# A change to a kernel

A Trainium2 kernel in Tile for eight cores. Each change is traced through the code before it is run; then its result is given, and at the end why.

## The inputs

From the reference program:

~~~python
kernel_name = 'mk_adj_resnorm_d2_adj_r2_90cfc2'
~~~

The reference program's inputs, by name, type and shape, before any split over the cores:

~~~text
x: bfloat16 [4096, 128]
adj: bfloat16 [4096, 4096]
L0_gnn_x2: bfloat16 [4096, 128]
L0_gnn_eps1: bfloat16 [1]
L0_gnn_eps2: bfloat16 [1]
L0_gnn_W1: bfloat16 [3, 128, 128]
L0_gnn_b1: bfloat16 [3, 128]
L0_gnn_W2: bfloat16 [3, 128, 128]
L0_gnn_b2: bfloat16 [3, 128]
L0_gnn_Wm: bfloat16 [128, 256]
L0_gnn_bm: bfloat16 [128]
L1_gnn_gcn_w: bfloat16 [128, 128]
L1_gnn_gcn_b: bfloat16 [128]
L1_gnn_ln_g: bfloat16 [128]
L1_gnn_ln_b: bfloat16 [128]
L1_gnn_w_in: bfloat16 [128, 512]
L1_gnn_conv_w: bfloat16 [256, 4]
L1_gnn_conv_b: bfloat16 [256]
L1_gnn_w_xp: bfloat16 [256, 40]
L1_gnn_w_dt: bfloat16 [8, 256]
L1_gnn_b_dt: bfloat16 [256]
L1_gnn_A_log: bfloat16 [256, 16]
L1_gnn_D_skip: bfloat16 [256]
L1_gnn_w_out: bfloat16 [256, 128]
~~~

## The kernel

This version passes the check below.

~~~python
from contextlib import ExitStack
import concourse.bass as bass
from concourse import mybir
from concourse.masks import make_identity
BF = mybir.dt.bfloat16
F32 = mybir.dt.float32
AF = mybir.ActivationFunctionType
ALU = mybir.AluOpType
GROUP = [list(range(8))]
N = 4096
KB = 32
NS = 2
W = 259
OD, EV = 2, 131
EPS = 1e-5
def input_shard_spec():
    return {}
def kernel(tc, ins, outs):
    nc = tc.nc
    out = outs[0]
    pid_s = nc.sync.partition_id()
    pid_v = nc.vector.partition_id()
    pid_g = nc.gpsimd.partition_id()
    ET = mybir.EngineType
    with (
        tc.tile_pool(name="cst", bufs=1) as cst,
        tc.tile_pool(name="big", bufs=1) as big,
        tc.tile_pool(name="wk", bufs=2) as wk,
        tc.tile_pool(name="ps", bufs=1, space=bass.MemoryType.PSUM) as ps,
        ExitStack() as late,
        tc.manual_schedule(engines={ET.PE, ET.Activation, ET.DVE, ET.Pool, ET.SP}),
    ):
        early = ExitStack()
        st1 = early.enter_context(tc.tile_pool(name="st1", bufs=1))
        ps1 = early.enter_context(tc.tile_pool(name="ps1", bufs=1, space=bass.MemoryType.PSUM))
        def mm(o, l, r, st=True, sp=True):
            nc.tensor.matmul(o, l, r, start=st, stop=sp)
        nc.scalar.preload_act_table_set("natural_log_exp_and_others")
        adj = ins["adj"]
        adj_v = adj[:, :].rearrange("(b p two) k -> b two p k", p=128, two=2)
        adj_n = [st1.tile([128, N], BF, name="adjn", bufs=4) for _ in range(2 * NS)]
        def load_adj(i, pieces):
            w = N // pieces
            for c in range(pieces):
                nc.sync.dma_start(
                    out=adj_n[i][:, c * w:(c + 1) * w],
                    in_=adj_v[bass.ds(pid_s + (i // 2) * 8, 1), i % 2, :, c * w:(c + 1) * w].rearrange("u p k -> (u p) k"),
                )
        xk = st1.tile([128, 16, 2, 128], BF, name="xk")
        x2k = st1.tile([128, 16, 2, 128], BF, name="x2k")
        halo = st1.tile([6, N], BF, name="halo")
        def load_x(t, name):
            v = ins[name][:, :].rearrange("(b p two) f -> p b two f", p=128, two=2)
            for c in range(2):
                nc.sync.dma_start(out=t[:, 8 * c:8 * c + 8], in_=v[:, 8 * c:8 * c + 8])
        load_adj(0, 4)
        load_x(xk, "x")
        load_adj(1, 4)
        load_x(x2k, "L0_gnn_x2")
        load_adj(2, 2)
        load_adj(3, 2)
        wrap = nc.sync.snap((pid_s * 256 + (N - 3)) % N)
        nc.sync.dma_start(out=halo[0:3, :], in_=adj[bass.ds(wrap, 3), :])
        nc.sync.dma_start(out=halo[3:6, :], in_=adj[bass.ds(pid_s * 256 + 2045, 3), :])
        ident = cst.tile([128, 128], BF, name="ident")
        make_identity(nc, ident[:])
        gd = nc.gpsimd.dma_start
        w_nat = cst.tile([128, 8, 128], BF, name="w_nat")
        for t, name in enumerate(("L0_gnn_W1", "L0_gnn_W2")):
            gd(out=w_nat[:, 3 * t:3 * t + 3, :], in_=ins[name][:, :, :].rearrange("l o f -> o l f"))
        gd(out=w_nat[:, 6:8, :], in_=ins["L0_gnn_Wm"][:, :].rearrange("o (t f) -> o t f", t=2))
        bcol_b = cst.tile([128, 9], BF, name="bcol_b")
        for t, name in enumerate(("L0_gnn_eps1", "L0_gnn_eps2")):
            gd(out=bcol_b[:, 6 + t:7 + t], in_=ins[name][:].rearrange("(u o) -> u o", u=1).to_broadcast([128, 1]))
        for t, name in enumerate(("L0_gnn_b1", "L0_gnn_b2")):
            gd(out=bcol_b[:, 3 * t:3 * t + 3], in_=ins[name][:, :].rearrange("l o -> o l"))
        bm_b = cst.tile([128, 128], BF, name="bm_b")
        gd(out=bm_b[:], in_=ins["L0_gnn_bm"][:].rearrange("(u o) -> u o", u=1).to_broadcast([128, 128]))
        gd(out=bcol_b[:, 8:9], in_=ins["L1_gnn_gcn_b"][:].rearrange("(p o) -> p o", o=1))
        OFF_CB, OFF_DT = 0, 256
        brow = cst.tile([128, 512], BF, name="brow")
        nc.vector.memset(brow[:], 0.0)
        w_xp = cst.tile([128, 2, 40], BF, name="w_xp")
        gd(out=w_xp[:], in_=ins["L1_gnn_w_xp"][:, :].rearrange("(a p) k -> p a k", p=128))
        w_in = cst.tile([128, 512], BF, name="w_in")
        gd(out=w_in[:], in_=ins["L1_gnn_w_in"][:, :])
        def late_weights():
            gd(out=cw_b[:], in_=ins["L1_gnn_conv_w"][:, :].rearrange("(a p) k -> p a k", p=128))
            gd(out=w_dt[:], in_=ins["L1_gnn_w_dt"][:, :])
            alog_v = ins["L1_gnn_A_log"][:, :].rearrange("(a c h d) n -> c (d n) a h", a=2, c=8, h=2)
            for a in range(2):
                gd(out=alog_b[:, 2 * a:2 * a + 2], in_=alog_v[bass.ds(pid_g, 1), :, a, :].rearrange("u p h -> (u p) h"))
            for o, name in ((OFF_CB, "L1_gnn_conv_b"), (OFF_DT, "L1_gnn_b_dt")):
                gd(out=brow[0:1, o:o + 256], in_=ins[name][:].rearrange("(u o) -> u o", u=1))
            gd(out=gcn_w[:], in_=ins["L1_gnn_gcn_w"][:, :])
            for t, name in enumerate(("L1_gnn_ln_g", "L1_gnn_ln_b")):
                gd(out=lng_b[:, t:t + 1], in_=ins[name][:].rearrange("(p o) -> p o", o=1))
            gd(out=dsk_b[:], in_=ins["L1_gnn_D_skip"][:].rearrange("(a p) -> p a", p=128))
            gd(out=w_out[:], in_=ins["L1_gnn_w_out"][:, :].rearrange("(a p) o -> p a o", p=128))
        cw_b = cst.tile([128, 2, 4], BF, name="cw_b")
        w_dt = cst.tile([8, 256], BF, name="w_dt")
        alog_b = cst.tile([128, 4], BF, name="alog_b")
        gcn_w = cst.tile([128, 128], BF, name="gcn_w")
        lng_b = cst.tile([128, 2], BF, name="lng_b")
        dsk_b = cst.tile([128, 2], BF, name="dsk_b")
        w_out = cst.tile([128, 2, 128], BF, name="w_out")
        ones = cst.tile([128, 256], BF, name="ones")
        nc.vector.memset(ones[:], 1.0)
        mean_m = cst.tile([128, 128], BF, name="mean_m")
        nc.vector.memset(mean_m[:], 1.0 / 128)
        eighth = cst.tile([128, 128], BF, name="eighth")
        nc.vector.memset(eighth[:], 0.125)
        epsc = cst.tile([128, 1], F32, name="epsc")
        nc.vector.memset(epsc[:], EPS)
        c40 = cst.tile([128, 1], F32, name="c40")
        nc.vector.memset(c40[:], 40.0)
        hmask = cst.tile([128, 8], F32, name="hmask")
        nc.vector.memset(hmask[:], 1.0)
        nc.vector.memset(hmask[:, 0:1], 0.0)
        states = [cst.tile([128, 2 + NS * 1024], BF, name=f"state{q}") for q in range(4)]
        for q in range(4):
            nc.vector.memset(states[q][:, 0:2], 0.0)
        cas = [cst.tile([128, 514], BF, name=f"cas{i}") for i in range(4)]
        for c in cas:
            nc.vector.memset(c[:, 0:1], 0.0)
            nc.vector.memset(c[:, 513:514], 0.0)
        xs_dt = [cst.tile([128, 8, 128], BF, name=f"xsdt{j}") for j in range(NS)]
        for t in xs_dt:
            nc.vector.memset(t[64:128].rearrange("p r m -> p (r m)"), 0.0)
        xs_du = [cst.tile([32, 8, 256], BF, name=f"xsdu{j}") for j in range(NS)]
        bcs = [cst.tile([128, 4, 8, 128], BF, name=f"bcs{j}") for j in range(NS)]
        hm = cst.tile([128, 1], F32, name="hm")
        cen_m = cst.tile([128, 128], BF, name="cen_m")
        w_t = cst.tile([128, 8, 128], BF, name="w_t")
        bcol = cst.tile([128, 9], F32, name="bcol")
        xb = cst.tile([128, NS, 2, 128], BF, name="xb")
        def setup_l0():
            nc.vector.tensor_copy(hm[:], hmask[:, bass.ds(pid_v, 1)])
            nc.vector.tensor_tensor(cen_m[:], ident[:], mean_m[:], ALU.subtract)
            pt = ps.tile([128, 8, 128], BF, name="pt", tag="c", bufs=2)
            for i in range(8):
                nc.tensor.transpose(pt[:, i, :], w_nat[:, i, :], ident[:])
            nc.scalar.copy(w_t[:], pt[:])
        def setup_cols():
            nc.vector.tensor_copy(bcol[:], bcol_b[:])
            nc.vector.tensor_scalar(bcol[:, 6:8], bcol[:, 6:8], 2.0, None, ALU.add)
        def setup_res():
            for j in range(NS):
                nc.vector.tensor_tensor(
                    xb[:, j], xk[:, bass.ds(pid_v + 8 * j, 1)].rearrange("p u two f -> p (u two) f"),
                    bm_b[:].unsqueeze(1).to_broadcast([128, 2, 128]), ALU.add)
        e0 = cst.tile([128, 4, 128], BF, name="e0")
        e1 = cst.tile([128, 4, 128], BF, name="e1")
        es = cst.tile([128, 4, 128], BF, name="es")
        rsel = cst.tile([128, 2, 4, 128], BF, name="rsel")
        a_sc = cst.tile([128, 4], F32, name="a_sc")
        mrow = cst.tile([128, W], BF, name="mrow")
        nc.vector.memset(mrow[:], 0.0)
        lnb_m = cst.tile([128, W], BF, name="lnb_m")
        lng = cst.tile([128, 2], F32, name="lng")
        dsk = cst.tile([128, 2], F32, name="dsk")
        cw = cst.tile([128, 2, 4], F32, name="cw")
        diag = cst.tile([128, 4, 2, 128], BF, name="diag")
        w_k = cst.tile([128, 4, 2, 128], BF, name="w_k")
        xdt_t = cst.tile([8, 2, 128], BF, name="xdt_t")
        w_c = cst.tile([128, 2, 256], BF, name="w_c")
        w_bc = cst.tile([128, 2, 2, 128], BF, name="w_bc")
        def setup_bc():
            for t in range(2):
                for a in range(2):
                    nc.gpsimd.tensor_copy(
                        w_bc[:, a, t, :].rearrange("p (d n) -> p d n", n=16),
                        w_xp[:, a, 8 + 16 * t:24 + 16 * t].unsqueeze(1).to_broadcast([128, 8, 16]),
                    )
        def setup_sel():
            for t, e in ((0, e0), (1, e1)):
                nc.gpsimd.tensor_copy(
                    e[:].rearrange("p (a h) (d n) -> p a (h d) n", a=2, n=16),
                    ident[:, 0:64].rearrange("p (a e c) -> p e a c", a=2, e=2)[:, t].unsqueeze(3).to_broadcast([128, 2, 16, 16]),
                )
            nc.gpsimd.tensor_add(es[:], e0[:], e1[:])
        def setup_diag():
            nc.gpsimd.tensor_copy(cw[:], cw_b[:])
            for k in range(4):
                for a in range(2):
                    nc.gpsimd.tensor_scalar(diag[:, k, a, :], ident[:], cw[:, a, k:k + 1], 0.0, ALU.mult, ALU.add)
        def setup_wk(k):
            pk = ps.tile([128, 2, 128], F32, name="pk", tag="c", bufs=2)
            for a in range(2):
                mm(pk[:, a, :], ones[:, 0:128], diag[:, k, a, :])
            nc.vector.tensor_tensor(w_k[:, k, :, :], pk[:], w_in[:, 0:256].rearrange("p (a c) -> p a c", a=2), ALU.mult)
        def setup_wc1():
            pt = ps.tile([8, 2, 128], BF, name="pt8", tag="c", bufs=2)
            for a in range(2):
                nc.tensor.transpose(pt[:, a, :], w_xp[:, a, 0:8], ident[:])
            nc.vector.tensor_copy(xdt_t[:], pt[:])
        def setup_wc2():
            pk = ps.tile([128, 2, 256], F32, name="pk2", tag="c", bufs=2)
            for a in range(2):
                mm(pk[:, a, :], xdt_t[:, a, :], w_dt[:])
            nc.scalar.copy(w_c[:], pk[:])
        def setup_rsel(t):
            pt = ps.tile([128, 4, 128], BF, name="pt", tag="t", bufs=2)
            for q in range(4):
                nc.tensor.transpose(pt[:, q, :], (e0, e1)[t][:, q, :], ident[:])
            nc.scalar.copy(rsel[:, t, :, :], pt[:])
        def setup_a():
            nc.scalar.activation(a_sc[:], alog_b[:], AF.Exp)
            nc.vector.tensor_scalar(a_sc[:], a_sc[:], -1.0, None, ALU.mult)
            nc.vector.tensor_copy(lng[:], lng_b[:])
            nc.vector.tensor_copy(dsk[:], dsk_b[:])
            for c0, c1 in ((0, OD), (EV - 1, EV)):
                nc.vector.tensor_scalar(mrow[0:1, c0:c1], hm[0:1, :].to_broadcast([1, c1 - c0]), 1e30, -1e30, ALU.mult, ALU.add)
            nc.vector.tensor_copy(lnb_m[:], lng_b[:, 1:2].to_broadcast([128, W]))
            nc.vector.tensor_scalar(lnb_m[:, 0:OD], lnb_m[:, 0:OD], hm[:], None, ALU.mult)
            nc.vector.tensor_scalar(lnb_m[:, EV - 1:EV], lnb_m[:, EV - 1:EV], hm[:], None, ALU.mult)
        adj_t = big.tile([128, KB, NS * W], BF, name="adj_t")
        x_new = cst.tile([128, NS, 2, 128], BF, name="x_new")
        x_all = big.tile([128, 16, 2, 128], BF, name="x_all")
        g_ps = [ps.tile([128, W], F32, name=f"g{j}", tag=f"g{j}") for j in range(NS)]
        axs = [ps1.tile([128, 2, 128], F32, name="ax", tag="ax", bufs=2) for i in range(4)]
        def layer_norm(srcs, dsts):
            n = len(srcs)
            mv = wk.tile([128, n, 2], F32, name="mv")
            for i, src in enumerate(srcs):
                st = wk.tile([128, 6], F32, name="st")
                nc.vector.bn_stats(st[:], src)
                nc.vector.bn_aggr(mv[:, i, :], st[:])
            yield
            lv = wk.tile([128, n, 1], F32, name="lv")
            nc.scalar.activation(lv[:], mv[:, :, 1:2], AF.Ln, bias=epsc[:])
            nc.scalar.activation(lv[:], lv[:], AF.Exp, scale=-0.5)
            yield
            for i in range(n):
                nc.vector.tensor_scalar(dsts[i], srcs[i], mv[:, i, 0:1], lv[:, i, :], ALU.subtract, ALU.mult)
        def l1_products(i, j, r0=0, r1=8):
            for r in range(r0, r1):
                b, two = (i // 2) * 8 + r, i % 2
                mm(g_ps[j][:], x_all[:, b, two, :], adj_t[:, 2 * b + two, j * W:(j + 1) * W], i == 0 and r == 0, i == 3 and r == 7)
        def tcol(i):
            return (i // 2) * W + (EV, OD)[i % 2]
        def tr(i, b):
            pt = ps.tile([128, 8, 128], BF, name="pt", tag="t", bufs=2)
            for k in range(8):
                kb = b * 8 + k
                src = adj_n[i][:, (kb // 2) * 256:(kb // 2 + 1) * 256].rearrange("p (m two) -> p two m", two=2)[:, kb % 2, :]
                nc.tensor.transpose(pt[:, k, :], src, ident[:])
            dst = adj_t[:, b * 8:(b + 1) * 8, tcol(i):tcol(i) + 128]
            if b % 2:
                nc.scalar.copy(dst, pt[:])
            else:
                nc.vector.tensor_copy(dst, pt[:])
        def prod(i, g):
            t = g // 4
            for kb in range((g % 4) * 8, (g % 4) * 8 + 8):
                mm(axs[i][:, t, :], (xk, x2k)[t][:, kb // 2, kb % 2, :], adj_t[:, kb, tcol(i):tcol(i) + 128], kb == 0, kb == KB - 1)
        def l0_chain(i):
            j, two = i // 2, i % 2
            hs = []
            for t in range(2):
                h = wk.tile([128, 128], BF, name=f"h{t}", bufs=3)
                if t == 0:
                    nc.scalar.mul(h[:], axs[i][:, t, :], bcol[:, 6:7])
                else:
                    nc.vector.tensor_scalar(h[:], axs[i][:, t, :], bcol[:, 7:8], None, ALU.mult)
                hs.append(h)
            yield
            for l in range(3):
                for t in range(2):
                    pl = ps.tile([128, 128], F32, name="pl", tag="c", bufs=2)
                    mm(pl[:], w_t[:, 3 * t + l, :], hs[t][:])
                    h = wk.tile([128, 128], BF, name=f"h{t}", bufs=3)
                    if t == 0:
                        nc.scalar.activation(h[:], pl[:], AF.Relu, bias=bcol[:, 3 * t + l:3 * t + l + 1])
                    else:
                        nc.vector.tensor_scalar(h[:], pl[:], bcol[:, 3 * t + l:3 * t + l + 1], 0.0, ALU.add, ALU.max)
                    hs[t] = h
                yield
            pl = ps.tile([128, 128], F32, name="pl", tag="c", bufs=2)
            mm(pl[:], ident[:], xb[:, j, two, :], True, False)
            for t in range(2):
                mm(pl[:], hs[t][:], w_t[:, 6 + t, :], False, t == 1)
            yield from layer_norm([pl[:]], [x_new[:, j, two, :]])
            dst = x_all[:, j * 8:(j + 1) * 8, two, :]
            with tc.collective(replica_groups=GROUP, shared_outs=[dst], sems=1) as cc:
                (sem,) = cc.sems
                inc = cc.remote_dma_broadcast_einops(dst, x_new[:, j, two, :], remote_sem=sem, repeat="R p f -> S p R f")
                cc.wait_inc(sem, inc, acquire=[dst])
            yield
        def halo_cols():
            pt = ps.tile([128, KB, 6], BF, name="pth", tag="t", bufs=2)
            for kb in range(KB):
                src = halo[:, (kb // 2) * 256:(kb // 2 + 1) * 256].rearrange("p (m two) -> p two m", two=2)[:, kb % 2, :]
                nc.tensor.transpose(pt[:, kb, :], src, ident[0:6, 0:6])
            for j in range(NS):
                nc.vector.tensor_copy(adj_t[:, :, j * W:j * W + 1], pt[:, :, 3 * j:3 * j + 1])
                nc.vector.tensor_copy(adj_t[:, :, j * W + 1:j * W + 2], pt[:, :, 3 * j + 2:3 * j + 3])
                nc.vector.tensor_copy(adj_t[:, :, j * W + EV - 1:j * W + EV], pt[:, :, 3 * j + 1:3 * j + 2])
        late_weights()
        setup_sel()
        setup_bc()
        setup_diag()
        for b in range(4):
            tr(0, b)
        setup_l0()
        for g in range(4):
            prod(0, g)
        tr(1, 0)
        tr(1, 1)
        prod(1, 0)
        tr(1, 2)
        prod(1, 1)
        tr(1, 3)
        prod(1, 2)
        prod(1, 3)
        for g in range(4, 8):
            prod(0, g)
        setup_cols()
        c0, c1, c2, c3 = (l0_chain(i) for i in range(4))
        next(c0)
        for g in range(4):
            prod(1, 4 + g)
            tr(2, g)
            next(c0)
            if g == 1:
                setup_res()
        next(c1)
        prod(2, 0)
        next(c0)
        prod(2, 1)
        tr(3, 0)
        next(c1)
        next(c0)
        prod(2, 2)
        tr(3, 1)
        next(c1)
        prod(2, 3)
        prod(2, 4)
        tr(3, 2)
        next(c1)
        prod(2, 5)
        tr(3, 3)
        next(c1)
        prod(2, 6)
        next(c1)
        prod(2, 7)
        next(c1)
        next(c2)
        halo_cols()
        prod(3, 0)
        prod(3, 1)
        next(c2)
        prod(3, 2)
        next(c2)
        prod(3, 3)
        next(c2)
        prod(3, 4)
        next(c2)
        prod(3, 5)
        next(c2)
        prod(3, 6)
        next(c2)
        prod(3, 7)
        next(c3)
        l1_products(0, 0, 0, 4)
        next(c3)
        l1_products(0, 0, 4, 8)
        next(c3)
        l1_products(0, 1, 0, 4)
        next(c3)
        l1_products(0, 1, 4, 8)
        next(c3)
        l1_products(1, 0, 0, 4)
        next(c3)
        l1_products(1, 0, 4, 8)
        next(c3)
        l1_products(1, 1)
        for k in range(4):
            setup_wk(k)
        setup_wc1()
        setup_a()
        l1_products(2, 0)
        setup_wc2()
        setup_rsel(0)
        setup_rsel(1)
        l1_products(3, 0)
        early.close()
        sc = late.enter_context(tc.tile_pool(name="sc", bufs=2, reuse_waits="tile"))
        ps2 = late.enter_context(tc.tile_pool(name="ps2", bufs=1, space=bass.MemoryType.PSUM, reuse_waits="tile"))
        zg = cst.tile([128, NS, 2, 2, 128], BF, name="zg")
        skip = cst.tile([128, NS, 2, 2, 128], BF, name="skip")
        kept = {}
        def chain(j):
            def pst(shape, name, tag=None):
                return ps.tile(shape, F32, name=name, tag=tag or ("c", "t")[j], bufs=1 if tag else 2)
            gt = wk.tile([128, W], BF, name="gt")
            nc.scalar.copy(gt[:], g_ps[j][:])
            yield
            ph = pst([128, W], "ph")
            if j == 0:
                mm(ph[:], ones[:, 0:128], mrow[:], True, False)
            mm(ph[:], gcn_w[:], gt[:], j == 1, True)
            hr = wk.tile([128, W], BF, name="hr")
            nc.scalar.activation(hr[:], ph[:], AF.Relu, bias=bcol[:, 8:9])
            yield
            pc = pst([128, W], "pc")
            mm(pc[:], cen_m[:], hr[:])
            sq = wk.tile([128, W], BF, name="sq")
            nc.scalar.activation(sq[:], pc[:], AF.Square)
            yield
            pv = pst([128, W], "pv")
            mm(pv[:], mean_m[:], sq[:])
            rs = wk.tile([128, W], F32, name="rsw")
            nc.scalar.activation(rs[:], pv[:], AF.Ln, bias=epsc[:])
            nc.scalar.activation(rs[:], rs[:], AF.Exp, scale=-0.5)
            yield
            hn = wk.tile([128, W], BF, name="hn")
            nc.vector.tensor_tensor(hn[:], pc[:], rs[:], ALU.mult)
            h = wk.tile([128, W], BF, name="hln")
            if j == 0:
                nc.vector.scalar_tensor_tensor(h[:], hn[:], lng[:, 0:1], lnb_m[:], ALU.mult, ALU.add)
            else:
                nc.vector.tensor_scalar(h[:], hn[:], lng[:, 0:1], lng[:, 1:2], ALU.mult, ALU.add)
            yield
            taps = ((OD - 2, EV - 1, OD - 1, EV), (EV - 1, OD - 1, EV, OD))
            ev = wk.tile([128, 2, 256], F32, name="ev")
            u = wk.tile([128, 2, 2, 128], BF, name="u")
            uf = u[:].rearrange("p a e m -> p a (e m)")
            pxs = []
            for a in range(2):
                px = pst([128, 2, 128], "px")
                pxf = px[:].rearrange("p e m -> p (e m)")
                mm(pxf, brow[:, OFF_CB + a * 128:OFF_CB + (a + 1) * 128], ones[:, 0:256], True, False)
                for e in range(2):
                    for k in range(4):
                        mm(px[:, e, :], w_k[:, k, a, :], h[:, taps[e][k]:taps[e][k] + 128], False, e == 1 and k == 3)
                nc.vector.tensor_scalar(ev[:, a, :], pxf, -40.0, None, ALU.max)
                pxs.append(pxf)
            yield
            for a in range(2):
                nc.scalar.activation(ev[:, a, :], ev[:, a, :], AF.Exp, scale=-1.0)
            for a in range(2):
                nc.scalar.activation(ev[:, a, :], ev[:, a, :], AF.Ln, bias=1.0)
            for a in range(2):
                nc.scalar.activation(ev[:, a, :], ev[:, a, :], AF.Exp, scale=-1.0)
                nc.vector.tensor_tensor(uf[:, a, :], pxs[a], ev[:, a, :], ALU.mult)
            yield
            pd = pst([128, 2, 256], "pd")
            pbc = pst([128, 2, 256], "pbc")
            for o in range(2):
                mm(pd[:, o, :], brow[:, OFF_DT + o * 128:OFF_DT + (o + 1) * 128], ones[:, 0:256], True, False)
                for a in range(2):
                    mm(pd[:, o, :], w_c[:, a, o * 128:(o + 1) * 128], uf[:, a, :], False, a == 1)
            for t in range(2):
                for a in range(2):
                    mm(pbc[:, t, :], w_bc[:, a, t, :], uf[:, a, :], a == 0, a == 1)
            bcb = wk.tile([128, 4, 128], BF, name="bcb")
            nc.vector.tensor_copy(bcb[:], pbc[:].rearrange("p t (e m) -> p (t e) m", e=2))
            yield
            av = wk.tile([128, 2, 256], F32, name="av")
            nc.scalar.activation(av[:], pd[:], AF.Abs)
            nc.scalar.activation(av[:], av[:], AF.Exp, scale=-1.0)
            nc.scalar.activation(av[:], av[:], AF.Ln, bias=1.0)
            yield
            sdt = wk.tile([128, 2, 2, 128], BF, name="sdt")
            nc.vector.scalar_tensor_tensor(sdt[:].rearrange("p a e m -> p a (e m)"), pd[:], 0.0, av[:], ALU.max, ALU.add)
            sdu = wk.tile([128, 2, 2, 128], BF, name="sdu")
            nc.vector.tensor_tensor(sdu[:], sdt[:], u[:], ALU.mult)
            kept[j] = (h, u, bcb, sdu, sdt)
            yield
        def exchange(j):
            h, u, bcb, sdu, sdt = kept[j]
            dt_d, du_d = xs_dt[j][0:64, :, :], xs_du[j][:]
            b_d, c_d = bcs[j][:, 0:2], bcs[j][:, 2:4]
            with tc.collective(replica_groups=GROUP, shared_outs=[dt_d, du_d, b_d, c_d], sems=4) as cc:
                s0, s1, s2, s3 = cc.sems
                inc_b = cc.remote_dma_broadcast_einops(b_d, bcb[:, 0:2, :], remote_sem=s2, repeat="R p g m -> S p g R m")
                inc_t = cc.remote_dma_broadcast_einops(
                    dt_d, sdt[:].rearrange("p a e m -> p (a e) m"), remote_sem=s0,
                    rearrange="R (S c) g m -> S (g c) R m", sizes=dict(S=8))
                inc_u = cc.remote_dma_broadcast_einops(
                    du_d, sdu[:].rearrange("p a e m -> p a (e m)"), remote_sem=s1,
                    rearrange="R (S c) a f -> S (a c) R f", sizes=dict(S=8))
                inc_c = cc.remote_dma_broadcast_einops(c_d, bcb[:, 2:4, :], remote_sem=s3, repeat="R p g m -> S p g R m")
                cc.wait_inc(s0, inc_t, acquire=[dt_d])
                cc.wait_inc(s1, inc_u, acquire=[du_d])
                cc.wait_inc(s2, inc_b, acquire=[b_d])
                cc.wait_inc(s3, inc_c, acquire=[c_d])
        skz = cst.tile([128, NS, 2, 2, 128], BF, name="skz")
        def gate(j):
            h, u, bcb, sdu, sdt = kept[j]
            pz = ps.tile([128, 2, 2, 128], F32, name="pz", tag="c", bufs=2)
            for a in range(2):
                for e in range(2):
                    mm(pz[:, a, e, :], w_in[:, 256 + a * 128:384 + a * 128], h[:, (EV, OD)[e]:(EV, OD)[e] + 128])
            pzf = pz[:].rearrange("p a e m -> p a (e m)")
            ez = wk.tile([128, 2, 256], F32, name="ez")
            nc.scalar.activation(ez[:], pzf, AF.Relu, bias=c40[:])
            nc.scalar.activation(ez[:], ez[:], AF.Exp, scale=-1.0, bias=c40[:])
            yield
            nc.scalar.activation(ez[:], ez[:], AF.Ln, bias=1.0)
            nc.scalar.activation(ez[:], ez[:], AF.Exp, scale=-1.0)
            yield
            nc.vector.tensor_tensor(zg[:, j].rearrange("p a e m -> p a (e m)"), pzf, ez[:], ALU.mult)
            pr = wk.tile([128, 128], BF, name="pr")
            nc.gpsimd.tensor_tensor(pr[:], bcb[:, 0, :], bcb[:, 2, :], ALU.mult)
            for a in range(2):
                nc.scalar.mul(skip[:, j, a], u[:, a], dsk[:, a:a + 1])
            yield
            pcb = ps.tile([128, 128], F32, name="pcb", tag="c", bufs=2)
            mm(pcb[:], eighth[:], pr[:])
            yield
            cbs = wk.tile([128, 128], F32, name="cbs")
            nc.scalar.copy(cbs[:], pcb[:])
            yield
            tcb = wk.tile([128, 2, 128], BF, name="tcb")
            nc.gpsimd.tensor_tensor(tcb[:], sdu[:, :, 0, :], cbs[:].unsqueeze(1).to_broadcast([128, 2, 128]), ALU.mult)
            nc.gpsimd.tensor_tensor(skip[:, j, :, 0, :], skip[:, j, :, 0, :], tcb[:], ALU.add)
            yield
            nc.gpsimd.tensor_tensor(skz[:, j], skip[:, j], zg[:, j], ALU.mult)
            yield
        steps = [(j, hf, q) for j in range(NS) for hf in range(2) for q in range(4)]
        NST = len(steps)
        live = {}
        def s_dma(s):
            j, hf, q = steps[s]
            r0 = 4 * hf
            ur = sc.tile([128, 4, 2, 128], BF, name="ur", bufs=4)
            nc.sync.dma_start(
                out=ur[:].rearrange("p r e m -> p (r e m)"),
                in_=xs_du[j][8 * q:8 * q + 8, r0:r0 + 4, :].rearrange("p r f -> p (r f)").unsqueeze(1).to_broadcast([8, 16, 1024]))
            live[s] = dict(ur=ur)
        def s_exp(s):
            j, hf, q = steps[s]
            d = live[s]
            xf = xs_dt[j][:, 4 * hf:4 * hf + 4, :].rearrange("p r m -> p (r m)")
            pa = ps2.tile([128, 2, 512], F32, name="pa")
            mm(pa[:, 0, :], e0[:, q, :], xf)
            mm(pa[:, 1, :], e1[:, q, :], xf)
            psm = ps.tile([128, 512], F32, name="psm", tag="g0")
            mm(psm[:], es[:, q, :], xf)
            d["a01"] = sc.tile([128, 2, 512], BF, name="a01", bufs=3)
            nc.scalar.activation(d["a01"][:], pa[:], AF.Exp, scale=a_sc[:, q:q + 1])
            d["ap"] = sc.tile([128, 512], F32, name="ap", bufs=3)
            nc.scalar.activation(d["ap"][:], psm[:], AF.Exp, scale=a_sc[:, q:q + 1])
        def s_bb(s):
            j, hf, q = steps[s]
            d = live[s]
            d["bb"] = sc.tile([128, 2, 512], BF, name="bb", bufs=3)
            nc.vector.tensor_tensor(
                d["bb"][:].rearrange("p e (r m) -> p e r m", r=4), d["ur"][:].rearrange("p r e m -> p e r m"),
                bcs[j][:, 0:2, 4 * hf:4 * hf + 4, :], ALU.mult)
        def s_pool(s):
            j, hf, q = steps[s]
            d = live[s]
            d["w"] = sc.tile([128, 512], BF, name="w", bufs=3)
            (nc.vector if s == 0 else nc.gpsimd).tensor_tensor(d["w"][:], d["bb"][:, 0, :], d["a01"][:, 1, :], ALU.mult)
            nc.gpsimd.tensor_tensor(
                cas[q][:, 1:513], bcs[j][:, 2, 4 * hf:4 * hf + 4, :].rearrange("p r m -> p (r m)"), d["a01"][:, 0, :], ALU.mult)
        def s_beta(s):
            d = live[s]
            d["pb"] = ps.tile([128, 512], F32, name="pb", tag="t", bufs=2)
            mm(d["pb"][:], ident[:], d["bb"][:, 1, :], True, False)
            mm(d["pb"][:], ident[:], d["w"][:], False, True)
        def s_scan(s):
            j, hf, q = steps[s]
            d = live[s]
            st = states[q]
            o = (2 * j + hf) * 512
            init = 0.0 if o == 0 else st[:, o + 1:o + 2]
            nc.vector.tensor_tensor_scan(st[:, o + 2:o + 514], d["ap"][:], d["pb"][:], init, ALU.mult, ALU.add)
        def s_y(s):
            j, hf, q = steps[s]
            d = live[s]
            st = states[q]
            o = (2 * j + hf) * 512
            d["y1"] = sc.tile([128, 512], BF, name="y1")
            c1 = bcs[j][:, 3, 4 * hf:4 * hf + 4, :].rearrange("p r m -> p (r m)")
            nc.vector.tensor_tensor(d["y1"][:], c1, st[:, o + 2:o + 514], ALU.mult)
            d["y0"] = sc.tile([128, 514], BF, name="y0")
            nc.vector.tensor_tensor(d["y0"][:], cas[q][:], st[:, o:o + 514], ALU.mult)
        ys = {}
        def s_out(s):
            j, hf, q = steps[s]
            d = live.pop(s)
            if q == 0:
                live["yp"] = ps.tile([128, 512], F32, name="yp", tag="g1")
            yp = live["yp"]
            mm(yp[:], rsel[:, 1, q, :], d["y1"][:], q == 0, False)
            mm(yp[:], rsel[:, 0, q, :], d["y0"][:, 1:513], False, q == 3)
            if q == 3:
                if hf == 0:
                    ys[j] = sc.tile([64, 8, 128], BF, name="ys")
                nc.scalar.copy(ys[j][:, 4 * hf:4 * hf + 4, :].rearrange("p r m -> p (r m)"), yp[0:64, :])
        def finish(j):
            yr = sc.tile([128, 4, 128], BF, name="yr")
            with tc.collective(replica_groups=GROUP, shared_outs=[yr[:]], sems=1) as cc:
                (sem,) = cc.sems
                inc = cc.remote_dma_broadcast_einops(
                    yr[:], ys[j][:], remote_sem=sem, rearrange="R (g c) S m -> S (R c) g m", sizes=dict(g=4))
                cc.wait_inc(sem, inc, acquire=[yr[:]])
            yield
            yield
            def early_part(o, e):
                mm(o, ident[:], x_new[:, j, e, :], True, False)
                for a in range(2):
                    mm(o, skz[:, j, a, e, :], w_out[:, a, :], False, False)
            if j == 0:
                pt = ps.tile([128, 2, 128], F32, name="po", tag="c", bufs=2)
                po = [pt[:, e, :] for e in range(2)]
            else:
                po = [ps.tile([128, 128], F32, name=f"po{e}", tag="c", bufs=2)[:] for e in range(2)]
                for e in range(2):
                    early_part(po[e], e)
            yg = sc.tile([128, 2, 2, 128], BF, name="yg")
            nc.vector.tensor_tensor(yg[:], yr[:].rearrange("p (a e) m -> p a e m", e=2), zg[:, j], ALU.mult)
            yield
            for e in range(2):
                if j == 0:
                    early_part(po[e], e)
                for a in range(2):
                    mm(po[e], yg[:, a, e, :], w_out[:, a, :], False, a == 1)
            yield
            fo = sc.tile([128, 2, 128], BF, name="fo")
            yield from layer_norm(po, [fo[:, e, :] for e in range(2)])
            yield
            fa = sc.tile([128, 8, 256], BF, name="fa")
            with tc.collective(replica_groups=GROUP, shared_outs=[fa[:]], sems=1) as cc:
                (sem,) = cc.sems
                inc = cc.remote_dma_broadcast_einops(fa[:], fo[:].rearrange("p e f -> p (e f)"), remote_sem=sem, repeat="R p f -> S p R f")
                cc.wait_inc(sem, inc, acquire=[fa[:]])
            nc.scalar.dma_start(
                out=out[j * 2048:(j + 1) * 2048, :].rearrange("(r p two) f -> p r (two f)", p=128, two=2), in_=fa[:])
            yield
        c0, c1 = chain(0), chain(1)
        junk = ps2.tile([128, 2, 512], F32, name="junk", tag="pa")
        junks = [junk[:, 0, :]]
        def warm(n=1):
            for _ in range(n):
                mm(junks[-1], ident[:], adj_t[:, 0, 0:512])
        next(c0)
        l1_products(2, 1, 0, 2)
        next(c0)
        l1_products(2, 1, 2, 6)
        next(c0)
        l1_products(2, 1, 6, 8)
        l1_products(3, 1, 0, 2)
        next(c0)
        l1_products(3, 1, 2, 8)
        next(c1)
        next(c1)
        next(c0)
        warm()
        next(c1)
        next(c1)
        next(c0)
        warm(3)
        next(c1)
        next(c0)
        warm(3)
        next(c0)
        next(c1)
        next(c0)
        warm(3)
        next(c0)
        exchange(0)
        next(c1)
        warm(3)
        next(c1)
        warm(2)
        def bg_gen():
            yield from gate(0)
            yield from gate(1)
        bg = bg_gen()
        fin = iter(())
        junks.append(ps.tile([128, 512], F32, name="junk2", tag="g1")[:])
        s_dma(0)
        s_dma(1)
        s_dma(2)
        s_exp(0)
        warm(2)
        s_exp(1)
        next(c1)
        warm(4)
        s_bb(0)
        s_pool(0)
        s_bb(1)
        s_beta(0)
        warm(3)
        for s in range(NST):
            if s + 3 < NST:
                s_dma(s + 3)
            if s + 2 < NST:
                s_exp(s + 2)
            s_scan(s)
            if s + 2 < NST:
                s_bb(s + 2)
            s_y(s)
            if s + 1 < NST:
                s_pool(s + 1)
                s_beta(s + 1)
            s_out(s)
            if s == 0:
                for _ in c1:
                    pass
                exchange(1)
            next(bg, None)
            if s >= 8:
                next(fin, None)
            if s == 7:
                fin = finish(0)
        for _ in bg:
            pass
        for _ in fin:
            pass
        for _ in finish(1):
            pass
~~~

## The check

Each version is built for the chip and then run in the instruction-level simulator with its race detector on. The run must end, and the outputs must be finite and agree with the reference within bounds. A version can fail by a data race, a semaphore race, a deadlock, NaN or inf, wrong values, a read of memory that it has not written, or a refusal by the build. The simulator fills memory that was never written with NaN and refuses most reads of bytes that still belong to an earlier tile. Tile gives a tile its slot at its first write; tiles of one tag take their slots in the order in which the code first writes them, while other ready work may be reordered; a deadlock over slots is found when the kernel is built. The race detector takes semaphore waits and drains, with what follows from them, as order. Queue order serves between TensorE's matmuls and transposes, except in the row-tile case below; on another engine it does not order a compute instruction's write after an earlier compute instruction's read, whatever the distance. It also counts as data races, when nothing orders them, two engines on one PSUM bank and 32-partition quadrant, reads included; two matmuls from different row tiles of one tiling mode into one bank and quadrant; and two Pool instructions in which different Q7 cores both read or both write the same 16 partitions, the cores being counted from each operand's start partition. A wait on an engine's compute instruction covers its earlier compute instructions. Most reads of SBUF or PSUM bytes last written under another tensor's name are refused, padding included.

## Change 1, to the kernel above

~~~diff
--- before.py
+++ after.py
@@ -195,15 +195,15 @@
                 nc.tensor.transpose(pt[:, a, :], w_xp[:, a, 0:8], ident[:])
             nc.vector.tensor_copy(xdt_t[:], pt[:])
         def setup_wc2():
-            pk = ps.tile([128, 2, 256], F32, name="pk2", tag="c", bufs=2)
+            pk = ps.tile([128, 2, 256], F32, name="pk2", tag="t", bufs=2)
             for a in range(2):
                 mm(pk[:, a, :], xdt_t[:, a, :], w_dt[:])
-            nc.scalar.copy(w_c[:], pk[:])
+            nc.vector.tensor_copy(w_c[:], pk[:])
         def setup_rsel(t):
             pt = ps.tile([128, 4, 128], BF, name="pt", tag="t", bufs=2)
             for q in range(4):
                 nc.tensor.transpose(pt[:, q, :], (e0, e1)[t][:, q, :], ident[:])
-            nc.scalar.copy(rsel[:, t, :, :], pt[:])
+            nc.vector.tensor_copy(rsel[:, t, :, :], pt[:])
         def setup_a():
             nc.scalar.activation(a_sc[:], alog_b[:], AF.Exp)
             nc.vector.tensor_scalar(a_sc[:], a_sc[:], -1.0, None, ALU.mult)
@@ -219,7 +219,7 @@
         x_all = big.tile([128, 16, 2, 128], BF, name="x_all")
         g_ps = [ps.tile([128, W], F32, name=f"g{j}", tag=f"g{j}") for j in range(NS)]
         axs = [ps1.tile([128, 2, 128], F32, name="ax", tag="ax", bufs=2) for i in range(4)]
-        def layer_norm(srcs, dsts):
+        def layer_norm(srcs, dsts, split=False):
             n = len(srcs)
             mv = wk.tile([128, n, 2], F32, name="mv")
             for i, src in enumerate(srcs):
@@ -231,7 +231,11 @@
             nc.scalar.activation(lv[:], mv[:, :, 1:2], AF.Ln, bias=epsc[:])
             nc.scalar.activation(lv[:], lv[:], AF.Exp, scale=-0.5)
             yield
-            for i in range(n):
+            if split:
+                nb = wk.tile([128, 1], F32, name="nb")
+                nc.vector.scalar_tensor_tensor(nb[:], mv[:, n - 1, 0:1], -1.0, lv[:, n - 1, :], ALU.mult, ALU.mult)
+                nc.scalar.activation(dsts[n - 1], srcs[n - 1], AF.Identity, bias=nb[:], scale=lv[:, n - 1, :])
+            for i in range(n - 1 if split else n):
                 nc.vector.tensor_scalar(dsts[i], srcs[i], mv[:, i, 0:1], lv[:, i, :], ALU.subtract, ALU.mult)
         def l1_products(i, j, r0=0, r1=8):
             for r in range(r0, r1):
@@ -377,12 +381,9 @@
         l1_products(1, 1)
         for k in range(4):
             setup_wk(k)
+        l1_products(2, 0)
         setup_wc1()
         setup_a()
-        l1_products(2, 0)
-        setup_wc2()
-        setup_rsel(0)
-        setup_rsel(1)
         l1_products(3, 0)
         early.close()
         sc = late.enter_context(tc.tile_pool(name="sc", bufs=2, reuse_waits="tile"))
@@ -517,7 +518,7 @@
             nc.gpsimd.tensor_tensor(tcb[:], sdu[:, :, 0, :], cbs[:].unsqueeze(1).to_broadcast([128, 2, 128]), ALU.mult)
             nc.gpsimd.tensor_tensor(skip[:, j, :, 0, :], skip[:, j, :, 0, :], tcb[:], ALU.add)
             yield
-            nc.gpsimd.tensor_tensor(skz[:, j], skip[:, j], zg[:, j], ALU.mult)
+            nc.vector.tensor_tensor(skz[:, j], skip[:, j], zg[:, j], ALU.mult)
             yield
         steps = [(j, hf, q) for j in range(NS) for hf in range(2) for q in range(4)]
         NST = len(steps)
@@ -591,7 +592,12 @@
             if q == 3:
                 if hf == 0:
                     ys[j] = sc.tile([64, 8, 128], BF, name="ys")
-                nc.scalar.copy(ys[j][:, 4 * hf:4 * hf + 4, :].rearrange("p r m -> p (r m)"), yp[0:64, :])
+                yd = ys[j][:, 4 * hf:4 * hf + 4, :].rearrange("p r m -> p (r m)")
+                if s == NST - 1:
+                    nc.scalar.copy(yd[:, 0:256], yp[0:64, 0:256])
+                    nc.vector.tensor_copy(yd[:, 256:512], yp[0:64, 256:512])
+                else:
+                    nc.scalar.copy(yd, yp[0:64, :])
         def finish(j):
             yr = sc.tile([128, 4, 128], BF, name="yr")
             with tc.collective(replica_groups=GROUP, shared_outs=[yr[:]], sems=1) as cc:
@@ -622,7 +628,7 @@
                     mm(po[e], yg[:, a, e, :], w_out[:, a, :], False, a == 1)
             yield
             fo = sc.tile([128, 2, 128], BF, name="fo")
-            yield from layer_norm(po, [fo[:, e, :] for e in range(2)])
+            yield from layer_norm(po, [fo[:, e, :] for e in range(2)], split=True)
             yield
             fa = sc.tile([128, 8, 256], BF, name="fa")
             with tc.collective(replica_groups=GROUP, shared_outs=[fa[:]], sems=1) as cc:
@@ -641,31 +647,32 @@
         next(c0)
         l1_products(2, 1, 0, 2)
         next(c0)
-        l1_products(2, 1, 2, 6)
-        next(c0)
-        l1_products(2, 1, 6, 8)
-        l1_products(3, 1, 0, 2)
-        next(c0)
-        l1_products(3, 1, 2, 8)
-        next(c1)
-        next(c1)
-        next(c0)
-        warm()
-        next(c1)
-        next(c1)
-        next(c0)
-        warm(3)
-        next(c1)
-        next(c0)
-        warm(3)
-        next(c0)
-        next(c1)
-        next(c0)
-        warm(3)
+        setup_wc2()
+        l1_products(2, 1, 2, 5)
+        next(c0)
+        setup_rsel(0)
+        l1_products(2, 1, 5, 7)
+        next(c0)
+        setup_rsel(1)
+        l1_products(2, 1, 7, 8)
+        l1_products(3, 1, 0, 4)
+        next(c0)
+        l1_products(3, 1, 4, 6)
+        next(c0)
+        l1_products(3, 1, 6, 8)
+        next(c1)
+        next(c0)
+        next(c1)
+        warm(2)
+        next(c0)
+        next(c1)
+        next(c0)
+        next(c1)
+        warm(2)
         next(c0)
         exchange(0)
         next(c1)
-        warm(3)
+        warm(2)
         next(c1)
         warm(2)
         def bg_gen():
@@ -678,15 +685,12 @@
         s_dma(1)
         s_dma(2)
         s_exp(0)
-        warm(2)
+        warm(1)
         s_exp(1)
-        next(c1)
-        warm(4)
         s_bb(0)
         s_pool(0)
         s_bb(1)
         s_beta(0)
-        warm(3)
         for s in range(NST):
             if s + 3 < NST:
                 s_dma(s + 3)
@@ -700,11 +704,14 @@
                 s_pool(s + 1)
                 s_beta(s + 1)
             s_out(s)
-            if s == 0:
+            if s < 3:
+                next(c1)
+            if s == 3:
                 for _ in c1:
                     pass
                 exchange(1)
-            next(bg, None)
+            if s >= 3:
+                next(bg, None)
             if s >= 8:
                 next(fin, None)
             if s == 7:
~~~

### Trace

1. Hunks in order.
   - `setup_wc2`: `pk2` moves from tag `c` to tag `t` (2 banks), and its evacuation moves from ScalarE to VectorE.
   - `setup_rsel`: evacuation moves to VectorE, tag `t` kept.
   - `layer_norm` gains `split`, a new `nb` tile and an ACTIVATE with Identity; `finish` passes `split=True`.
   - `setup_wc1`, `setup_a`, `setup_wc2` and `setup_rsel` calls are moved.
   - `skz` multiply moves from Pool to VectorE.
   - `s_out` splits the last `yp` copy over ScalarE and VectorE.
   - The interleaving of `c0`, `c1`, `l1_products` and `warm` is rewritten, and the `next(c1)` after `s_exp(1)` is removed.
   - In the step loop `c1` advances once per step for s = 0, 1, 2 and drains at s = 3; `bg` starts at s = 3.

2. `setup_wc2` writes `pk2` of shape [128, 2, 256] F32, which is 2048 bytes per partition, one bank. It reads `xdt_t`, written in `setup_wc1` before `l1_products(3, 0)`, and `w_dt`, loaded in `late_weights`. Its result `w_c` is first read in step 8 of `chain(0)`, later than the call. The two `setup_rsel` tiles follow on tag `t`, each evacuated on VectorE right after its transposes. No `chain(1)` tile exists yet, so tag `t` turns over freely here.

3. Are the g1 sums complete before `chain(1)` reads them? New calls for j = 1: (2,1) covers 0–2, 2–5, 5–7, 7–8; (3,1) covers 0–4, 4–6, 6–8. All sixteen products come once, the last with `i == 3 and r == 7`, ahead of the first `next(c1)`, which copies `g_ps[1]`. Complete.

4. Count of `chain` steps by their yields: 1 `gt`; 2 `ph`/`hr`; 3 `pc`/`sq`; 4 `pv`/`rs`; 5 `hn`/`h`; 6 both `px` and `ev` max; 7 exponentials and `uf`; 8 `pd`, `pbc`, `bcb`; 9 `av`; 10 `sdt`, `sdu`, `kept[j]`. For `c0` the new code has ten `next(c0)` before `exchange(0)`, so `kept[0]` exists there.

5. For `c1`: four `next(c1)` precede `exchange(0)`: one after `l1_products(3, 1, 6, 8)`, one before `warm(2)`, one between two `next(c0)`, one before the second `warm(2)`. Two more follow `exchange(0)`. So `chain(1)` stands at step 6 when the scan prologue begins. In the old order eight steps were done by then, and a ninth came after `s_exp(1)`.

6. What does step 6 leave open? `pst` for j = 1 takes tag `t` with `bufs=2`. The loop `for a in range(2)` makes two `px` tiles, both appended to `pxs`. Each gets one of the two slots of `t`. Step 6 reads them once, for `ev` max, but step 7 reads both again: `nc.vector.tensor_tensor(uf[:, a, :], pxs[a], ev[:, a, :], ALU.mult)`. Neither slot can be released before that VectorE instruction.

7. Who wants tag `t` next? The prologue runs `s_exp(0)`, `s_exp(1)`, `s_bb(0)`, `s_pool(0)`, `s_bb(1)`, `s_beta(0)`. In `s_beta`, `d["pb"] = ps.tile([128, 512], F32, name="pb", tag="t", bufs=2)`, first written by `mm(d["pb"][:], ident[:], d["bb"][:, 1, :], True, False)`. That matmul is the third first write on `t` after the two `px`, so it needs the slot of `px` a = 0 back.

8. Where does step 7 of `chain(1)` sit? The removed `next(c1)` was the only one between `s_exp(1)` and the loop. Trip s = 0 does `s_dma(3)`, `s_exp(2)`, `s_scan(0)`, `s_bb(2)`, `s_y(0)`, `s_pool(1)`, `s_beta(1)`, `s_out(0)`, and only then `if s < 3: next(c1)`. So on VectorE `s_scan(0)` precedes the `uf` multiplies of step 7.

9. Can VectorE go round `s_scan(0)`? It reads `d["pb"][:]`, which is written by `s_beta(0)`. The kernel opens `tc.manual_schedule(engines={ET.PE, ET.Activation, ET.DVE, ET.Pool, ET.SP})`, which names all five engines, DVE included, so their instructions keep the code's order. The Trainium skill states under "PSUM — Partial Sum Buffer" that the VectorE queue is strict FIFO, so the chip would not let the later multiply overtake either.

10. The cycle, written out: `s_beta(0)` on TensorE needs a `t` slot; both slots wait for `uf[:, a, :] = pxs[a] * ev` on VectorE; that multiply is behind `s_scan(0)` on VectorE; `s_scan(0)` waits for `pb` from `s_beta(0)`. No trip of the loop finishes, because the wait is met at s = 0. `s_beta(1)` also precedes step 7 and also wants `t`. Could another bank serve? The tag is fixed at two buffers and `ph`, `pc`, `pv` are merely earlier in the same two.

11. Remaining places. `bg` from s = 3: `gate(0)` has seven yields, so s = 3 to 9; `skz[:, 0]` is written at s = 9, and `finish(0)` reads it in `early_part` at s = 11. `zg[:, 0]` is written at s = 5 and read at s = 10. `gate(1)` begins at s = 10, after `kept[1]`, set at s = 3. The order would serve.

12. `exchange(1)` at s = 3 is ahead of step s = 8, the first to read `xs_dt[1]` in `s_exp(8)`, emitted at s = 6; `s_dma(8)` is emitted at s = 5. Both are later than the collective and its waits.

13. `split`: `nb` is -mean * rstd, from `mv` and `lv` in SBUF at F32. The ACTIVATE computes func(scale * in + bias), which gives (x - mean) * rstd. The activation-LUT page says cheap functions, identity-like ones among them, sit in every set as filler, and an ACTIVATE takes per-partition scale and bias pointers, so operands are legal. For j = 0 both `po` halves share one bank with ScalarE and VectorE reading; Tile serializes same-bank pairs of two engines within a tensor. The split `yp` copy of the last step closes for the same reason.

14. Weighing: values and operands of the new accesses look sound, but the `px`/`pb` contest for tag `t` closes a wait cycle at the first scan step on every ordering the manual schedule permits. The forecast is a slot deadlock reported while the kernel is built.

Verdict before the run: it deadlocks (chance of passing: 4 in 100).

### Result

The version deadlocked.

~~~text
concourse.bass_interp.DeadlockException: Deadlock detected!
Tile pb_1211 (needed by I-1212, InstMatmult from kernel.py::37) is waiting for a slot of tag 't' of pool 'ps' (bufs=2); all of that tag's slots are held by px_1154, px_1165.
Tile ur_1319 (needed by I-1320, InstDMACopy from kernel.py::530) is waiting for a slot of tag 'ur' (without tag= or offset=, a tile's tag is its name) of pool 'sc' (bufs=4); all of that tag's slots are held by ur_1183, ur_1214, ur_1249, ur_1289.
If the tiles on a line above must be live at the same time, raise bufs= for their tag or give some of them another tag.
Core 0, ins I-1213, InstMatmult from kernel.py::37 deadlocked waiting for instruction I-1212, InstMatmult from kernel.py::37 to start in instruction I-1213
Core 0, ins I-1217, InstMatmult from kernel.py::37 deadlocked waiting for instruction I-1213, InstMatmult from kernel.py::37 to start in instruction I-1217
Core 0, ins I-1222, InstActivation from kernel.py::544 deadlocked waiting for instruction I-1218, InstMatmult from kernel.py::37 to complete in instruction I-1222
Core 0, ins I-1222, InstActivation from kernel.py::544 deadlocked waiting for instruction I-1217, InstMatmult from kernel.py::37 to complete in instruction I-1222
Core 0, ins I-1224, InstActivation from kernel.py::546 deadlocked waiting for instruction I-1220, InstMatmult from kernel.py::37 to complete in instruction I-1224
Core 0, ins I-1224, InstActivation from kernel.py::546 deadlocked waiting for instruction I-1222, InstActivation from kernel.py::544 to start in instruction I-1224
Core 0, ins I-1225, InstTensorScalarPtr from kernel.py::572 deadlocked waiting for instruction I-1213, InstMatmult from kernel.py::37 to complete in instruction I-1225
Core 0, ins I-1227, InstTensorTensor from kernel.py::551 deadlocked waiting for instruction I-1225, InstT
~~~

## Trying a fix

Trace step 10 found it: `pb_1211`, needed by I-1212, wants tag `t`, held by `px_1154` and `px_1165`. The later pair `pd`, `pbc` would close the same cycle with `s_scan(1)`. All three names therefore go to tag `c`, which `chain(0)` has finished using.

~~~diff
--- before.py
+++ after.py
@@ -394,5 +394,5 @@
         def chain(j):
             def pst(shape, name, tag=None):
-                return ps.tile(shape, F32, name=name, tag=tag or ("c", "t")[j], bufs=1 if tag else 2)
+                return ps.tile(shape, F32, name=name, tag=tag or ("c", "t")[j], bufs=2)
             gt = wk.tile([128, W], BF, name="gt")
             nc.scalar.copy(gt[:], g_ps[j][:])
@@ -430,5 +430,5 @@
             pxs = []
             for a in range(2):
-                px = pst([128, 2, 128], "px")
+                px = pst([128, 2, 128], "px", "c")
                 pxf = px[:].rearrange("p e m -> p (e m)")
                 mm(pxf, brow[:, OFF_CB + a * 128:OFF_CB + (a + 1) * 128], ones[:, 0:256], True, False)
@@ -447,6 +447,6 @@
                 nc.vector.tensor_tensor(uf[:, a, :], pxs[a], ev[:, a, :], ALU.mult)
             yield
-            pd = pst([128, 2, 256], "pd")
-            pbc = pst([128, 2, 256], "pbc")
+            pd = pst([128, 2, 256], "pd", "c")
+            pbc = pst([128, 2, 256], "pbc", "c")
             for o in range(2):
                 mm(pd[:, o, :], brow[:, OFF_DT + o * 128:OFF_DT + (o + 1) * 128], ones[:, 0:256], True, False)
~~~

Tag `t` is left to `pb` once the prologue begins. On `c`, the `px` pair follows the tenth step of `chain(0)`, `pd` and `pbc` follow step 7 at s = 0, and `pz` follows the drain at s = 3. Later `po` and `pcb` need two slots at most. No bank is added, since both tags keep two buffers. The remaining risk is an unrelated fault of the change, in the split copies or the moved setup, that the deadlock hid. Chance of passing: 88 in 100.

The patched version passed the check.

The run confirms that tag `c` carries all three names and the build finds no wait cycle; the patched version was not run on a chip. The patch cures the fault and keeps the change, but `pz` now also queues behind `pd` and `pbc` of `chain(1)`. The move of `pd` and `pbc` was not tested alone. One name in the cause is wrong: "would close the same cycle with `s_scan(1)`" should name `s_scan(2)`, because step 8 now comes at the end of s = 1.

## Why change 1 failed

A slot of a tag passes on only after its tile's last reader, and here that reader was queued behind an instruction that waits for the slot's next tile. The rule comes from the code and the message. Before the change, eight `next(c1)` came ahead of the prologue, so both `px` were read for the last time before `s_beta(0)`. The `ur` line is likely a consequence, since `s_bb(2)` also stands behind `s_scan(0)`.

On a chip. The build stops while the instructions are being ordered, so no program exists and nothing reaches a chip.

The trace in hindsight. The forecast was right, and steps 6 to 10 decided it.

Recounted: ten `next(c0)` before `exchange(0)`, six `next(c1)` before the loop, eight in the earlier order with a ninth after `s_exp(1)`.

Step 9 inferred from `tc.manual_schedule(engines=...)` that code order is kept, and the result agrees with it. The patched version keeps the parts that steps 11 to 13 examine, and it passed the check.

To carry over. When a change delays a generator's steps past another user of the same pool tag, list which of its tiles are still unreleased at that user's first write, and check whether the instruction that releases them is queued behind something waiting for that user.
